# Ordering the two bias loads into the shared one-hot buffer behind the edge loops of a two-layer GNN kernel

A Trainium2 kernel in raw Bass, reviewed for correctness before it was run.

## The reference

~~~python
import numpy as np
import jax
import jax.numpy as jnp
def _softmax(x, axis=-1):
    return jax.nn.softmax(x, axis=axis)
def _gelu(x):
    return jax.nn.gelu(x, approximate=True)
def _silu(x):
    return jax.nn.silu(x)
def _sigmoid(x):
    return jax.nn.sigmoid(x)
def _layernorm(x, axis=-1, eps=1e-05):
    m = jnp.mean(x, axis=axis, keepdims=True)
    v = jnp.var(x, axis=axis, keepdims=True)
    return (x - m) / jnp.sqrt(v + eps)
def _scatter_add(tgt, idx, src, axis=0):
    return tgt.at[idx].add(src)
def _segment_sum(src, seg, n):
    return jax.ops.segment_sum(src, seg, n)
kernel_name = 'mk_gnn_resnorm_d2_gnn_r8_9a1a3d'
def setup_inputs(seed: int=0):
    np.random.seed(seed)
    _w = jnp.asarray
    def _rec_inputs():
        import jax
        import jax.numpy as jnp
        _gk = jax.random.key(seed)
        x = -0.0002117 + 1 * jax.random.normal(jax.random.fold_in(_gk, 1), (3125, 1024), jnp.float32)
        src = jax.random.randint(jax.random.fold_in(_gk, 2), (50000,), 0, 3125, jnp.int32)
        dst = jax.random.randint(jax.random.fold_in(_gk, 3), (50000,), 0, 3125, jnp.int32)
        _o = jnp.argsort(dst, stable=True)
        src = src[_o]
        dst = dst[_o]
        edge_weight = jax.random.uniform(jax.random.fold_in(_gk, 13), (50000,), jnp.float32, 0.0, 0.999994)
        return (x, src, dst, edge_weight)
    x, src, dst, edge_weight = _rec_inputs()
    def _L0_gnn_setup():
        import jax, jax.numpy as jnp
        import numpy as np
        N = 3125
        E = 50000
        H = 4
        C = 256
        D_IN = 1024
        NEG_SLOPE = 0.2
        key = jax.random.key(seed)
        k1, k2, k3, k4, k5, k6 = jax.random.split(key, 6)
        x = jax.random.normal(k1, (N, D_IN), dtype=jnp.float32)
        edge_index = jax.random.randint(k2, (2, E), 0, N, dtype=jnp.int64)
        scale = 1.0 / np.sqrt(D_IN)
        W = jax.random.normal(k3, (D_IN, H * C), dtype=jnp.float32) * scale
        att_src = jax.random.normal(k4, (H, C), dtype=jnp.float32) * 0.1
        att_dst = jax.random.normal(k5, (H, C), dtype=jnp.float32) * 0.1
        bias = jax.random.normal(k6, (H * C,), dtype=jnp.float32) * 0.01
        return {'x': x, 'edge_index': edge_index, 'W': W, 'att_src': att_src, 'att_dst': att_dst, 'bias': bias}
    _L0_gnn_all = _L0_gnn_setup()
    _L0_gnn_in = {k: v for k, v in _L0_gnn_all.items() if k in ('W', 'att_src', 'att_dst', 'bias')}
    del _L0_gnn_all
    def _L1_gnn_setup():
        import jax, jax.numpy as jnp
        import numpy as np
        N_NODES = 2048
        N_EDGES = 16384
        D = 1024
        key = jax.random.key(seed)
        k_x, k_w, k_W, k_s, k_d = jax.random.split(key, 5)
        x = jax.random.normal(k_x, (N_NODES, D), dtype=jnp.float32)
        edge_w = jax.random.uniform(k_w, (N_EDGES,), dtype=jnp.float32)
        W = jax.random.normal(k_W, (D, D), dtype=jnp.float32) * (1.0 / np.sqrt(D))
        b = jnp.zeros((D,), dtype=jnp.float32)
        src = jax.random.randint(k_s, (N_EDGES,), 0, N_NODES)
        dst = jax.random.randint(k_d, (N_EDGES,), 0, N_NODES)
        return {'x': x, 'edge_w': edge_w, 'W': W, 'b': b, 'src': src, 'dst': dst}
    _L1_gnn_all = _L1_gnn_setup()
    _L1_gnn_in = {k: v for k, v in _L1_gnn_all.items() if k in ('W', 'b')}
    del _L1_gnn_all
    return {'x': x, 'src': src, 'dst': dst, 'edge_weight': edge_weight, 'L0_gnn_W': _L0_gnn_in['W'], 'L0_gnn_att_src': _L0_gnn_in['att_src'], 'L0_gnn_att_dst': _L0_gnn_in['att_dst'], 'L0_gnn_bias': _L0_gnn_in['bias'], 'L1_gnn_W': _L1_gnn_in['W'], 'L1_gnn_b': _L1_gnn_in['b']}
def reference(x, src, dst, edge_weight, L0_gnn_W, L0_gnn_att_src, L0_gnn_att_dst, L0_gnn_bias, L1_gnn_W, L1_gnn_b):
    import jax
    import jax.numpy as jnp
    def _L0_gnn_ref(x, edge_index, W, att_src, att_dst, bias):
        import jax, jax.numpy as jnp
        import numpy as np
        N = 3125
        E = 50000
        H = 4
        C = 256
        D_IN = 1024
        NEG_SLOPE = 0.2
        xp = (x @ W).reshape(N, H, C)
        a_src = jnp.einsum('nhc,hc->nh', xp, att_src)
        a_dst = jnp.einsum('nhc,hc->nh', xp, att_dst)
        loops = jnp.arange(N, dtype=edge_index.dtype)
        src = jnp.concatenate([edge_index[0], loops])
        dst = jnp.concatenate([edge_index[1], loops])
        e = jax.nn.leaky_relu(a_src[src] + a_dst[dst], NEG_SLOPE)
        m = jax.ops.segment_max(e, dst, num_segments=N)
        ee = jnp.exp(e - m[dst])
        z = jax.ops.segment_sum(ee, dst, num_segments=N)
        alpha = ee / z[dst]
        msgs = xp[src] * alpha[:, :, None]
        out = jax.ops.segment_sum(msgs, dst, num_segments=N)
        out = out.reshape(N, H * C) + bias
        return jax.nn.relu(out)
    def _L1_gnn_ref(x, edge_w, W, b, src, dst):
        import jax, jax.numpy as jnp
        import numpy as np
        N_NODES = 2048
        N_EDGES = 16384
        D = 1024
        n = x.shape[0]
        ones = jnp.ones_like(edge_w)
        w_out = jax.ops.segment_sum(edge_w, src, num_segments=n)
        w_in = jax.ops.segment_sum(edge_w, dst, num_segments=n)
        c = edge_w * jax.lax.rsqrt(w_out[src] * w_in[dst])
        deg_out = jnp.clip(jax.ops.segment_sum(ones, src, num_segments=n), 1.0)
        deg_in = jnp.clip(jax.ops.segment_sum(ones, dst, num_segments=n), 1.0)
        xs = x * jax.lax.rsqrt(deg_out)[:, None]
        msg = xs[src] * c[:, None]
        agg = jax.ops.segment_sum(msg, dst, num_segments=n)
        agg = agg * jax.lax.rsqrt(deg_in)[:, None]
        return jax.nn.relu(agg @ W + b)
    edge_index = jnp.stack([src, dst])
    x = _layernorm(x + _L0_gnn_ref(x, edge_index, L0_gnn_W, L0_gnn_att_src, L0_gnn_att_dst, L0_gnn_bias), axis=-1)
    x = _layernorm(x + _L1_gnn_ref(x, edge_weight, L1_gnn_W, L1_gnn_b, src, dst), axis=-1)
    return x
_drawn_inputs = setup_inputs
def setup_inputs(seed=0):
    import zlib
    import numpy as np
    out = dict(_drawn_inputs(seed))
    spreads = {'L1_gnn_b': (0.0, 0.1)}
    factors = {'edge_weight': 8.0, 'L0_gnn_bias': 7.912, 'L1_gnn_W': 4.283}
    for name, (base, spread) in spreads.items():
        noise = np.random.default_rng([zlib.crc32(name.encode()), seed]).standard_normal(out[name].shape)
        drawn = base * np.exp(spread * noise) if base else spread * noise
        out[name] = jnp.asarray(drawn.astype(out[name].dtype))
    for name, factor in factors.items():
        out[name] = (out[name] * factor).astype(out[name].dtype)
    return out
~~~

## The kernel before

This version failed with a data race:

~~~text
RaceCondition: Single-core race (core 0)
WRITE(hots) without proper synchronization with prior op WRITE(hots) which is DVE instruction #3458, but this WRITE is only synchronized with DVE instructions through #3455. The current op is SDMA packets on HWDGE queue of SP (qSPDynamicHW) engines 0 (#112 on engine 0).
Prior Instruction I-3418 : DVE TensorScalarPtr out=[dt.float32@hots_set:[[2560, 128], [1, 128]]] in=[dt.float32@iota_f_set:[[256, 128], [1, 128]], dt.float32@relT_set:R[DVE_tmp_3423][[512, 128], [1, 1]]] op0=AluOpType.is_equal reverse0=False op1=AluOpType.bypass reverse1=False apply_transpose=False is_tensor_scalar_addr=False is_scalar_tensor_tensor=False is_tensor_tensor_scan=False negate_second_output=False 
Current Instruction I-222 :  SP DMACopy wait:S[rows_used0]>=224 out=[dt.float32@hots_set:[[2560, 1], [1, 1024]]] in=[dt.float32@bias0_set:[[1024, 1], [1, 1024]]] queue=qSPDynamicHW mode=Copy oob_is_err=True cce_op=AluOpType.bypass single_packet=False ant_dge_precooked=True  update:S[bias0_in]+=16
~~~

Parts that the change does not touch are left out, as marked.

~~~python
from contextlib import ExitStack
import concourse.bass as bass
from concourse import mybir
P = 128
N = 3125
NT = -(-N // P)
NP = NT * P
D = 1024
KT = D // P
H = 4
C = D // H
E = 50000
EB = 256
NB = -(-E // EB)
VISITS = NB + NT - 1
VPAD = 2 * P
G = VPAD // P
HALF = EB // P
TILES = VISITS * HALF
RING = 8
VPI = RING // HALF
ITERS = VISITS // VPI
ROW1 = D + 4
NV = 10
BIG = float(2.0 ** 100)
SLOPE = 0.2
EPS = 1e-5
XP_BANKS = ((0, 1), (2, 3), (5, 6))
assert VISITS % VPI == 0 and VISITS <= VPAD
ALU = mybir.AluOpType
ACT = mybir.ActivationFunctionType
AX = mybir.AxisListType
# ... lines 33 to 50 left out
        self.turn, self.at = turn, turn * 2 + slot
    def __add__(self, n):
        return self.at + n
    def __sub__(self, n):
        return self.at - n
    def __mul__(self, n):
        return self.at * n
def gnn_kernel(nc, xT, x, src_blocks, dst_blocks, w_blocks, W0, att_src, att_dst, bias0, W1, bias1, out):
    ctx = ExitStack()
    with ctx:
        def sb(name, shape, dt=F32):
            return ctx.enter_context(nc.sbuf_tensor(name, shape, dt))
        def sem(name):
            return ctx.enter_context(nc.semaphore(name))
        xp_dram = nc.dram_tensor("xp_rows", [NP, D], F32, kind="Internal").ap()
        as_dram = nc.dram_tensor("source_scores", [NP, H], F32, kind="Internal").ap()
        rel_dram = nc.dram_tensor("relative_dst", [VPAD, EB], BF16, kind="Internal").ap()
        x1_dram = nc.dram_tensor("x1_rows", [NP, ROW1], F32, kind="Internal").ap()
        psum = ctx.enter_context(nc.psum_tensor("psum", [P, 8, 512], F32))
        bank = [psum[:, i, :] for i in range(8)]
        def pair(b):
            return psum[:, 2 * b:2 * b + 2, :]
        sums = sb("sums", [P, NT * D])
        Wt = sb("Wt", [P, KT, D])
        rows = sb("rows", [P, RING * ROW1])
        vals = sb("vals", [P, (TILES + HALF) * NV])
        relT = sb("relT", [P, VPAD * HALF])
        srcT = sb("srcT", [P, VPAD * HALF], I32)
        hots = sb("hots", [P, 4, (1 + H) * P])
        iota_f = sb("iota_f", [P, EB])
        ident = sb("ident", [P, P])
        visit_no = sb("visit_no", [P, G])
        tab = sb("tab", [P, NT * 2 * H])
        nodesum = sb("nodesum", [P, NT * NV])
        tile_of = sb("tile_of", [1, VPAD], I32)
        fsrc = sb("fsrc", [P, NT])
        idx = sb("idx", [P, RING], I32)
        fdst = sb("fdst", [P, NT])
        zero1 = sb("zero1", [P, 1])
        valv = vals[:, :].rearrange("p (u k) -> p u k", k=NV)
        nodev = nodesum[:, :].rearrange("p (j k) -> p j k", k=NV)
        tabv = tab[:, :].rearrange("p (j k) -> p j k", k=2 * H)
        def cut(tensor, at, n):
            return tensor[:, at:at + n]
        xT_ring = [cut(rows, b * D, D).rearrange("p (k n) -> p k n", k=KT) for b in range(5)]
        xp_stage = [cut(rows, (5 + b) * D, D) for b in range(2)]
        row_ring = [cut(rows, q * ROW1, ROW1) for q in range(RING)]
        x_in = [cut(rows, b * D, D) for b in range(2)]
        xp_in = [cut(rows, (2 + b) * D, D) for b in range(2)]
        mix = [cut(rows, (4 + b) * D, D) for b in range(2)]
        x1_out = [cut(rows, 6 * D + b * ROW1, ROW1) for b in range(2)]
        agg = [cut(rows, b * D, D) for b in range(2)]
        aggT = [cut(rows, (2 + b) * D, D).rearrange("p (k n) -> p k n", k=KT) for b in range(2)]
        x1_in = [cut(rows, (6 + b) * D, D) for b in range(2)]
        hots_flat = hots[:, :, :].rearrange("p q c -> p (q c)")
        bias_at = hots_flat[:, 0:D]
        diag = [hots_flat[:, D + b * H * P:D + (b + 1) * H * P] for b in range(2)]
        spare = hots_flat[:, 2 * D:]
        r_self = spare[:, 0:NT * H]
        c_self = spare[:, 104:104 + (NT + 1) * H]
        t_self = spare[:, 208:208 + NT * H]
        stats = [spare[:, 312 + b * 20:312 + b * 20 + 12] for b in range(2)]
        moments = [spare[:, 312 + b * 20 + 12:312 + b * 20 + 14] for b in range(2)]
        spread = [spare[:, 312 + b * 20 + 14:312 + b * 20 + 16] for b in range(2)]
        ones1 = spare[0:1, 352:352 + P]
        place = [0]
        def take(n):
            at = place[0]
            place[0] += n
            assert place[0] <= NT * D
            return cut(sums, at, n)
        def take3(a, b):
            return take(a * b).rearrange("p (a b) -> p a b", a=a)
        ad_flat = take(TILES * 2 * H)
        adT = ad_flat.rearrange("p (u k) -> p u k", k=2 * H)
        att = ad_flat[:, 0:2 * H * C].rearrange("p (h c) -> p h c", c=C)
        dump = ad_flat[:, 2 * H * C:2 * H * C + 4 * C]
        wa = take3(KT, 2 * H)
        iota_i = take(EB).bitcast(I32)
        visit_i = take(G).bitcast(I32)
        ends_i = take(2 * NB).bitcast(I32)
        ends_t = take(2 * NB).bitcast(I32)
        ends_f = take(2 * NB)
        ones_row = take(EB)
        span = take(NB)
        endk = take(2 * NB)
        tmp_row = take(NB)
        tcount = take(G)
        mask = take(NB)
        ksel = take(G)
        jv = take(G)
        jv2 = take(G)
        j128 = take(G)
        block_i = take(G).bitcast(I32)
        dst_i = take3(G, EB).bitcast(I32)
        src_i = take3(G, EB).bitcast(I32)
        w_f = take3(G, EB)
        dst_f = take3(G, EB)
        src_f = take3(G, EB)
        rel_f = take3(G, EB)
        rel_c = take(G * EB // 2).bitcast(BF16).rearrange("p (g e) -> p g e", g=G)
        brk = take(2 * G * EB).rearrange("p (a g e) -> p a g e", a=2, g=G)
        pen = take(2 * G * EB).rearrange("p (a g e) -> p a g e", a=2, g=G)
        ends2 = take3(G, 2)
        shift = take(VPAD + 2)
        near = take(4 * G).rearrange("p (a g k) -> p a g k", a=2, g=G)
        lastT = take(VPAD * HALF)
        tab3 = take(NT * 3 * 2 * H // 2).bitcast(BF16).rearrange("p (j t k) -> p j t k", t=3, k=2 * H)
        res = take3(NT, 2 * H)
        asT = take((1 + VPAD * HALF // RING) * RING * H)
        seg = take(2 * H * G * EB).rearrange("p (a h g e) -> p a h g e", a=2, h=H, g=G)
        lo_i = take(VPAD * HALF).bitcast(I32)
        lo_f = take(VPAD * HALF)
        hi_f = take(VPAD * HALF)
        okT = take(VPAD * HALF)
        wokT = take(VPAD * HALF)
        tip = take(2 * G * H).rearrange("p (a g h) -> p a g h", a=2, g=G)
        rst = take(2 * G * H).rearrange("p (a g h) -> p a g h", a=2, g=G)
        rst_h = take3(2, VPAD)
        carry = take3(2, VPAD + 1)
        seed = take(2 * G * H).rearrange("p (a g h) -> p a g h", a=2, g=G)
        stage = [take(4 * H) for _ in range(2)]
        hist_f = take(4 * NT)
        zero50 = take(P)
        asT3 = asT.rearrange("p (u h) -> p u h", h=H)[:, RING:, :]
        seg_flat = seg.rearrange("p a h g e -> p (a h g e)")
        rel_bc = [seg_flat[:, b * 2 * EB:(b + 1) * 2 * EB].bitcast(BF16) for b in range(5)]
        hotT = [hots_flat[:, b * 2 * EB:(b + 1) * 2 * EB].bitcast(BF16) for b in range(5)]
        s = {}
        def S(name):
            if name not in s:
                s[name] = sem(name)
            return s[name]
        for name in """vector_order vector_passed pool_order pool_passed consts ends_in W0_in att_in xT_in0 xT_in1 xT_in2 xT_in3 xT_in4
            xT_scored block_ends_ready block_ends_spread blocks_known blocks_in tiles_ready tiles_turned
            rel_clamped rel_stored rel_bc0 rel_bc1 rel_bc2 rel_bc3 rel_bc4 tile_of_ready hotT_ready hotT_used
            spread_taken block_tips block_tips_turned tips_shifted tips_back wa_ready scores_out scores_stored
            edge_turned edge_taken node_parts src_index_ready xp_done xp_taken xp_copied xp_stored0 xp_stored1 W1_in
            index_copied scores_got0 scores_got1 source_scores_ready histo_ready histo_used histo_done histo_flags
            as_turned first_scan carry_turned carry_ready seeds_turned seg_ready seg_turned seg_taken exp_in exp_out
            weights_in0 sums_zero factors_in factors_out
            rows_in0 rows_in1 rows_in2 rows_in3 rows_in4 rows_in5 rows_in6 rows_in7
            rows_used0 rows_used1 hot_ready0 hot_ready1 scaled_v0 scaled_v1 scaled_a0 scaled_a1 sums_taken0 sums_taken1
            bias0_in bias1_in x_in0 x_in1 self_in self_out self_ready diag_ready mixed sums_read variance0 variance1
            deviation0 deviation1 x_free x1_ready x1_stored0 x1_stored1
            agg_ready agg_turned aggT_ready product_ready product_taken x1_free x1_in0 x1_in1 out_ready out_stored0 out_stored1
            dst_sq_in dst_sq_out sums_zero1""".split():
            S(name)
        v, a, pe, gp, sp = nc.vector, nc.scalar, nc.tensor, nc.gpsimd, nc.sync
        def by_tiles(eng, body):
            with eng.Fori(0, NT // 2) as i:
                body(Tile(i, 0), 0)
                body(Tile(i, 1), 1)
            body(NT - 1, 0)
        def turn_of(j, b):
            return (j - b) // 2 if isinstance(j, int) else j.turn
        def ahead(eng, body):
            with eng.Fori(0, (NT - 3) // 2) as i:
                body(Tile(i, 0), 0)
                body(Tile(i, 1), 1)
            body(NT - 3, 0)
        def by_visits(eng, body):
            with eng.Fori(0, ITERS) as i:
                for k in range(VPI):
                    body(i, k)
        block = ctx.enter_context(nc.Block())
        @block.sync
        def _(eng):
            with nc.allow_non_contiguous_dma(reason="two words of each block"):
                eng.dma_start(ends_i[0:1, 0:NB], dst_blocks[0:NB, 0:1].rearrange("b e -> e b")).then_inc(s["ends_in"], 16)
                eng.dma_start(ends_i[0:1, NB:2 * NB],
                              dst_blocks[0:NB, EB - 1:EB].rearrange("b e -> e b")).then_inc(s["ends_in"], 16)
            eng.dma_start(Wt[:, :, :], W0.rearrange("(k p) n -> p k n", p=P)).then_inc(s["W0_in"], 16)
            eng.dma_start(att[:, 0:H, :], att_src.unsqueeze(0).broadcast_to([P, H, C])).then_inc(s["att_in"], 16)
            eng.dma_start(att[:, H:2 * H, :], att_dst.unsqueeze(0).broadcast_to([P, H, C])).then_inc(s["att_in"], 16)
            xT_tiles = xT.rearrange("(k p) n -> p k n", p=P)
            with eng.Fori(0, NT // 5) as i:
                for b in range(5):
                    eng.wait_ge(s["xT_scored"], i * 5 + b + 1)
                    eng.dma_start(xT_ring[b], xT_tiles[:, :, bass.ds(i * (5 * P) + b * P, P)]).then_inc(s[f"xT_in{b}"], 16)
            eng.wait_ge(s["rel_clamped"], 1)
            eng.dma_start(rel_dram.rearrange("(g s) e -> s g e", g=G), rel_c).then_inc(s["rel_stored"], 16)
            eng.wait_ge(s["rel_stored"], 16)
            flat = rel_dram.rearrange("s e -> (s e)").unsqueeze(0)
            with eng.Fori(0, 11) as i:
                for b in range(5):
                    eng.wait_ge(s["hotT_ready"], i * 5 + b + 1)
                    eng.dma_start(rel_bc[b], flat[:, bass.ds(i * (5 * 4 * EB) + b * 4 * EB, 4 * EB)]
                                  .broadcast_to([P, 4 * EB])).then_inc(s[f"rel_bc{b}"], 16)
            for b in range(5):
                eng.wait_ge(s["xT_scored"], NT + b + 1)
                eng.dma_start(xT_ring[b], xT_tiles[:, :, b * P:(b + 1) * P]).then_inc(s[f"xT_in{b}"], 16)
            with eng.Fori(0, NT // 5 - 1) as i:
                for b in range(5):
                    eng.wait_ge(s["xp_done"], i * 10 + 2 * b + 2)
                    eng.dma_start(xT_ring[b], xT_tiles[:, :, bass.ds(i * (5 * P) + (5 + b) * P, P)]) \
                        .then_inc(s[f"xT_in{b}"], 16)
            eng.wait_ge(s["xp_done"], 2 * NT)
            eng.dma_start(Wt[:, :, :], W1.rearrange("(k p) n -> p k n", p=P)).then_inc(s["W1_in"], 16)
            eng.wait_ge(s["rows_used0"], VPI + VISITS)
            eng.dma_start(bias_at[0:1, :], bias0.unsqueeze(0)).then_inc(s["bias0_in"], 16)
            def load_x(j, b):
                eng.wait_ge(s["x_free"], j + 1)
                eng.dma_start(x_in[b], x[bass.ds(j * P, P), :]).then_inc(s[f"x_in{b}"], 16)
                eng.dma_start(xp_in[b], xp_dram[bass.ds(j * P, P), :]).then_inc(s[f"x_in{b}"], 16)
            by_tiles(eng, load_x)
            eng.wait_ge(s["rows_used1"], VPI + VISITS)
            eng.dma_start(bias_at, bias1.unsqueeze(0).broadcast_to([P, D])).then_inc(s["bias1_in"], 16)
            def load_x1(j, b):
                eng.wait_ge(s["x1_free"], j + 1)
                eng.dma_start(x1_in[b], x1_dram[bass.ds(j * P, P), 0:D]).then_inc(s[f"x1_in{b}"], 16)
            by_tiles(eng, load_x1)
        @block.gpsimd
        def _(eng):
            order = Tally(s["pool_order"])
            def passed(sem, value):
                eng.wait_ge(sem, value)
                eng.sem_inc(s["pool_passed"], 1)
            gp.iota(iota_i, pattern=[[1, EB]], base=0, channel_multiplier=0).then_inc(s["consts"], 1)
            gp.iota(visit_i, pattern=[[P, G]], base=0, channel_multiplier=1).then_inc(s["consts"], 1)
            eng.wait_ge(s["blocks_known"], 1)
            for g in range(G):
                off = bass.IndirectOffsetOnAxis(ap=block_i[:, g:g + 1], axis=0)
                for to, dram in ((dst_i, dst_blocks), (src_i, src_blocks), (w_f, w_blocks)):
                    gp.indirect_dma_start(to[:, g, :], None, dram, off).then_inc(s["blocks_in"], 16)
            eng.wait_ge(s["src_index_ready"], 1)
            eng.wait_ge(s["scores_stored"], 16)
            def gather_scores(half, i, first):
                if not first:
                    passed(s[f"scores_got{half}"], i * 64)
                    order.inc(gp.tensor_copy(asT[:, bass.ds(i * (RING * H) + half * 4 * H, 4 * H)], stage[half]))
                order.inc(gp.tensor_copy(idx[:, half * 4:half * 4 + 4], srcT[:, bass.ds(i * RING + half * 4, 4)]))
                passed(order.sem, order.value())
                for q in range(4):
                    gp.indirect_dma_start(stage[half][:, q * H:(q + 1) * H], None, as_dram,
                                          bass.IndirectOffsetOnAxis(ap=idx[:, half * 4 + q:half * 4 + q + 1], axis=0)) \
                        .then_inc(s[f"scores_got{half}"], 16)
            gather_scores(0, 0, True)
            gather_scores(1, 0, True)
            with eng.Fori(0, ITERS - 1) as i:
                order.enter(i, 4)
                gather_scores(0, i + 1, False)
                gather_scores(1, i + 1, False)
                order.leave(ITERS - 1)
            for half in range(2):
                eng.wait_ge(s[f"scores_got{half}"], 64 * ITERS)
                gp.tensor_copy(asT[:, ITERS * RING * H + half * 4 * H:ITERS * RING * H + half * 4 * H + 4 * H],
                               stage[half]).then_inc(s["source_scores_ready"], 1)
            def gather_rows(layer, table, width):
                def visit(i, k):
                    passed(s[f"rows_used{layer}"], i * VPI + k + 1)
                    order.inc(gp.tensor_copy(idx[:, k * 2:k * 2 + 2], srcT[:, bass.ds(i * RING + k * 2, 2)]))
                    passed(order.sem, order.value())
                    for q in (2 * k, 2 * k + 1):
                        gp.indirect_dma_start(row_ring[q][:, 0:width], None, table,
                                              bass.IndirectOffsetOnAxis(ap=idx[:, q:q + 1], axis=0)) \
                            .then_inc(s[f"rows_in{q}"], 16)
                with eng.Fori(0, ITERS) as i:
                    order.enter(i, VPI)
                    for k in range(VPI):
                        visit(i, k)
                    order.leave(ITERS)
            eng.wait_ge(s["xp_stored0"], 16 * NT * 3 // 5)
            eng.wait_ge(s["xp_stored1"], 16 * NT * 2 // 5)
            gather_rows(0, xp_dram, D)
            def store_x1(j, b):
                eng.wait_ge(s["sums_read"], j + 3)
                gp.tensor_copy(sums[:, bass.ds(j * D, D)], zero1[:, :].broadcast_to([P, D])).then_inc(s["sums_zero1"], 1)
                eng.wait_ge(s["x1_ready"], j + 1)
                gp.dma_start(x1_dram[bass.ds(j * P, P), :], x1_out[b]).then_inc(s[f"x1_stored{b}"], 16)
            by_tiles(eng, store_x1)
            eng.wait_ge(s["x1_stored0"], 16 * (NT - NT // 2))
            eng.wait_ge(s["x1_stored1"], 16 * (NT // 2))
            gather_rows(1, x1_dram, ROW1)
            def store_out(j, b):
                eng.wait_ge(s["out_ready"], j + 1)
                gp.dma_start(out[bass.ds(j * P, P), :], mix[b]).then_inc(s[f"out_stored{b}"], 16)
            with eng.Fori(0, NT // 2) as i:
                store_out(i * 2, 0)
                store_out(i * 2 + 1, 1)
            eng.wait_ge(s["out_ready"], NT)
            gp.dma_start(out[(NT - 1) * P:N, :], mix[0][0:N - (NT - 1) * P, :]).then_inc(s["out_stored0"], 16)
            eng.wait_ge(s["out_stored0"], 16 * (NT - NT // 2))
            eng.wait_ge(s["out_stored1"], 16 * (NT // 2))
        @block.tensor
        def _(eng):
            eng.wait_ge(s["block_ends_ready"], 1)
            pe.matmul(bank[5][:, 0:2 * NB], ones_row[0:1, 0:P], endk[0:1, :], start=True, stop=True) \
                .then_inc(s["block_ends_spread"], 1)
            eng.wait_ge(s["tiles_ready"], 1)
            for g in range(G):
                ins = pe.transpose(bank[6][0:1, g * P:(g + 1) * P], jv[:, g:g + 1], ident[:, :])
            ins.then_inc(s["tiles_turned"], 1)
            eng.wait_ge(s["block_tips"], 1)
            for g in range(G):
                ins = pe.transpose(bank[7][0:2, g * P:(g + 1) * P], ends2[:, g, :], ident[:, :])
            ins.then_inc(s["block_tips_turned"], 1)
            eng.wait_ge(s["tips_shifted"], 1)
            for side in range(2):
                for g in range(G):
                    ins = pe.transpose(bank[4][:, (side * G + g) * 2:(side * G + g) * 2 + 2],
                                       shift[0:2, g * P + 2 * side:g * P + 2 * side + P], ident[0:2, 0:2])
            ins.then_inc(s["tips_back"], 1)
            eng.wait_ge(s["edge_turned"], 1)
            for n, item in enumerate((src_f, rel_f, w_f, brk[:, 1])):
                for g in range(G):
                    for h2 in range(HALF):
                        ins = pe.transpose(bank[n][:, (g * HALF + h2) * P:(g * HALF + h2 + 1) * P],
                                           item[:, g, h2 * P:(h2 + 1) * P], ident[:, :])
                ins.then_inc(s["edge_taken"], 1)
            eng.wait_ge(s["wa_ready"], KT * 2 * H)
            with eng.Fori(0, NT // 5) as i:
                for b in range(5):
                    eng.wait_ge(s[f"xT_in{b}"], i * 16 + 16)
                    for k in range(KT):
                        ins = pe.matmul(bank[5][:, bass.ds(i * (5 * 2 * H) + b * 2 * H, 2 * H)], xT_ring[b][:, k, :],
                                        wa[:, k, :], start=(k == 0), stop=(k == KT - 1))
                    ins.then_inc(s["xT_scored"], 1)
            eng.wait_ge(s["node_parts"], 1)
            eng.wait_ge(s["tile_of_ready"], 1)
            eng.wait_ge(s["edge_taken"], 8)
            with eng.Fori(0, 11) as i:
                for b in range(5):
                    eng.wait_ge(s["hotT_ready"], i * 5 + b + 6)
                    eng.wait_ge(s["spread_taken"], i * 5 + b + 1)
                    for q in range(4):
                        j = eng.value_load(tile_of[0:1, bass.ds(i * 20 + b * 4 + q, 1)], min_val=0, max_val=NT - 1)
                        for h2 in range(HALF):
                            t = q * HALF + h2
                            ins = pe.matmul(bank[b][:, t * 24:(t + 1) * 24], hotT[b][:, t * P:(t + 1) * P],
                                            tab3.rearrange("p j t k -> p (j t k)")[:, bass.ds(j * 24, 24)],
                                            start=True, stop=True)
                    ins.then_inc(s["hotT_used"], 1)
            eng.wait_ge(s["spread_taken"], 5 + 55)
            with eng.Fori(0, NT // 5) as i:
                for b in range(5):
                    eng.wait_ge(s[f"xT_in{b}"], i * 16 + 16 * (NT // 5) + 16)
                    for c in range(2):
                        eng.wait_ge(s["xp_taken"], i * 10 + b * 2 + c + 1)
                        pb = bank[XP_BANKS[b % 3][c]]
                        for k in range(KT):
                            ins = pe.matmul(pb[:, :], xT_ring[b][:, k, :], Wt[:, k, c * 512:(c + 1) * 512],
                                            start=(k == 0), stop=(k == KT - 1))
                        ins.then_inc(s["xp_done"], 1)
            eng.wait_ge(s["histo_flags"], 1)
            pe.matmul(bank[4][:, 0:2 * NT], zero50[:, :], zero50[:, 0:2 * NT], start=True, stop=False, skip_group_check=True)
            with eng.Fori(0, ITERS) as i:
                for q in range(RING):
                    eng.wait_ge(s["histo_ready"], i * RING + q + 1)
                    pe.matmul(bank[4][:, 0:2 * NT], hots[:, q % 4, 0:P], hots[:, q % 4, P:P + 2 * NT], start=False,
                              stop=False, skip_group_check=True).then_inc(s["histo_used"], 1)
            pe.matmul(bank[4][:, 0:2 * NT], zero50[:, :], zero50[:, 0:2 * NT], start=False, stop=True,
                      skip_group_check=True).then_inc(s["histo_done"], 1)
            eng.wait_ge(s["source_scores_ready"], 2)
            eng.wait_ge(s["xp_taken"], 4 + 2 * NT)
            for h in range(H):
                for g in range(G):
                    for h2 in range(HALF):
                        u = asT3[:, g * P * HALF:(g + 1) * P * HALF, h].rearrange("p (s a) -> p s a", a=HALF)[:, :, h2]
                        ins = pe.transpose(bank[h][:, (g * HALF + h2) * P:(g * HALF + h2 + 1) * P], u, ident[:, :])
                ins.then_inc(s["as_turned"], 1)
            eng.wait_ge(s["first_scan"], 1)
            for side in range(2):
                for g in range(G):
                    pe.transpose(bank[5][0:H, side * VPAD + g * P:side * VPAD + (g + 1) * P], tip[:, side, g, :], ident[:, :])
                    ins = pe.transpose(bank[6][0:H, side * VPAD + g * P:side * VPAD + (g + 1) * P], rst[:, side, g, :],
                                       ident[:, :])
            ins.then_inc(s["carry_turned"], 1)
            eng.wait_ge(s["carry_ready"], 1)
            for side in range(2):
                for g in range(G):
                    ins = pe.transpose(bank[7][:, (side * G + g) * H:(side * G + g + 1) * H],
                                       carry[0:H, side, g * P + side:g * P + side + P], ident[0:H, 0:H])
            ins.then_inc(s["seeds_turned"], 1)
            for h in range(H):
                eng.wait_ge(s["seg_ready"], h + 1)
                for g in range(G):
                    for h2 in range(HALF):
                        ins = pe.transpose(bank[4 + h][:, (g * HALF + h2) * P:(g * HALF + h2 + 1) * P],
                                           seg[:, 0, h, g, h2 * P:(h2 + 1) * P], ident[:, :])
                ins.then_inc(s["seg_turned"], 1)
            def carry_rows(layer):
                def visit(i, k):
                    b = k % 2
                    eng.wait_ge(s[f"scaled_v{layer}"], i * VPI + k + 1)
                    eng.wait_ge(s[f"scaled_a{layer}"], i * VPI + k + 1)
                    eng.wait_ge(s[f"sums_taken{layer}"], i * VPI + k + 1)
                    for h2 in range(HALF):
                        q = 2 * k + h2
                        slot = q % 4
                        eng.wait_ge(s[f"rows_in{q}"], i * 16 + 16 * ITERS * layer + 16)
                        if layer == 0:
                            for h in range(H):
                                pe.matmul(psum[:, 2 * b + h // 2, (h % 2) * C:(h % 2 + 1) * C],
                                          hots[:, slot, (1 + h) * P:(2 + h) * P], row_ring[q][:, h * C:(h + 1) * C],
                                          start=(h2 == 0 and h % 2 == 0), stop=(h2 == 1), skip_group_check=True)
                            ins = pe.matmul(bank[4 + b][:, 0:NV], hots[:, slot, 0:P],
                                            vals[:, bass.ds(i * (RING * NV) + q * NV, NV)],
                                            start=(h2 == 0), stop=(h2 == 1))
                        else:
                            for c in range(2):
                                ins = pe.matmul(psum[:, 2 * b + c, :], hots[:, slot, P:2 * P],
                                                row_ring[q][:, c * 512:(c + 1) * 512], start=(h2 == 0), stop=(h2 == 1))
                    ins.then_inc(s[f"rows_used{layer}"], 1)
                by_visits(eng, visit)
            carry_rows(0)
            eng.wait_ge(s["bias0_in"], 16)
            eng.wait_ge(s["self_ready"], 1)
# ... lines 459 to 471 left out
            eng.wait_ge(s["W1_in"], 16)
            eng.wait_ge(s["sums_taken1"], 2 + VISITS)
            def turn_sums(j, b):
                eng.wait_ge(s["agg_ready"], j + 1)
# ... lines 476 to 495 left out
        def _(eng):
# ... lines 497 to 549 left out
            def scale1(i, k):
                eng.wait_ge(s["hot_ready1"], i * VPI + k + 1)
                for q in (2 * k, 2 * k + 1):
                    eng.wait_ge(s[f"rows_in{q}"], i * 16 + 16 * ITERS + 16)
# ... lines 554 to 562 left out
            def take_turned(j, b):
# ... lines 564 to 566 left out
                a.copy(aggT[b].rearrange("p k n -> p (k n)"), psum[:, 4:6, :].rearrange("p c n -> p (c n)")) \
                    .then_inc(s["aggT_ready"], 1)
            eng.wait_ge(s["sums_taken1"], 2 + VISITS)
            for j in range(2):
                scale_sums(j, j)
# ... lines 572 to 576 left out
        def _(eng):
# ... lines 578 to 647 left out
            def turned(n, to, width=1):
                eng.wait_ge(s["edge_taken"], n + 1)
                for g in range(G):
                    cnt = min(P, VISITS - g * P)
                    src = bank[n][:, g * HALF * P:(g + 1) * HALF * P].rearrange("p (a s) -> p s a", a=HALF)[:, 0:cnt, :]
                    dst = to[:, g * P * HALF:(g * P + cnt) * HALF].rearrange("p (s a) -> p s a", a=HALF)
# ... lines 654 to 740 left out
            for h in range(H):
                eng.wait_ge(s["seg_turned"], h + 1)
                for g in range(G):
                    cnt = min(P, VISITS - g * P)
                    src = bank[4 + h][:, g * HALF * P:(g + 1) * HALF * P].rearrange("p (a s) -> p s a", a=HALF)[:, 0:cnt, :]
                    u = slice(g * P * HALF, (g * P + cnt) * HALF)
# ... lines 747 to 764 left out
            def build(layer, i, k, n):
# ... lines 766 to 773 left out
                if layer == 0:
                    for h2 in range(HALF):
                        u, slot = i * RING + 2 * k + h2, (2 * k + h2) % 4
                        for h in range(2):
                            ins = v.tensor_scalar(hots[:, slot, (1 + h) * P:(2 + h) * P], iota_f[:, 0:P],
                                                  relT[:, bass.ds(u, 1)], vals[:, bass.ds(u * NV + h, 1)],
                                                  ALU.is_equal, ALU.mult)
                    ins.then_inc(s["scaled_v0"], 1)
            def take_sums(layer, i, k):
                n = i * VPI + k
# ... lines 784 to 792 left out
            def edge_loop(layer):
                build(layer, 0, 0, 0)
                with eng.Fori(0, ITERS) as i:
                    for k in range(VPI):
                        build(layer, i, k + 1, i * VPI + k + 1)
                        take_sums(layer, i, k)
                eng.wait_ge(s[f"sums_taken{layer}"], 2 + VISITS)
            eng.sem_inc(s["scaled_v1"], VISITS)
            edge_loop(0)
            tv = t_self.rearrange("p (j h) -> p j h", h=H)
# ... lines 803 to 878 left out
def kernel(x, src, dst, edge_weight, L0_gnn_W, L0_gnn_att_src, L0_gnn_att_dst, L0_gnn_bias, L1_gnn_W, L1_gnn_b):
# ... lines 880 to 897 left out
    args = {n: nc.dram_tensor(n, v.shape, mybir.dt.from_np(v.dtype), kind="ExternalInput").ap() for n, v in arrays.items()}
    out = nc.dram_tensor("out", (N, D), F32, kind="ExternalOutput").ap()
# ... lines 900 to 903 left out
~~~

## The change

The one-hot buffer `hots` is used again after each edge loop: its first 1024 columns become `bias_at`, which the sync engine fills by DMA. The edge loop builds one visit ahead, so the Vector engine makes one more pair of one-hot tiles than the Tensor engine consumes, and `rows_used` does not cover that last build. The change makes the sync engine also wait for the final build of each layer, through `scaled_v0` for layer 0 and `hot_ready1` for layer 1, before it loads `bias0` and `bias1`.

~~~diff
--- before.py
+++ after.py
@@ -247,15 +247,17 @@
                         .then_inc(s[f"xT_in{b}"], 16)
             eng.wait_ge(s["xp_done"], 2 * NT)
             eng.dma_start(Wt[:, :, :], W1.rearrange("(k p) n -> p k n", p=P)).then_inc(s["W1_in"], 16)
             eng.wait_ge(s["rows_used0"], VPI + VISITS)
+            eng.wait_ge(s["scaled_v0"], VISITS + 1)
             eng.dma_start(bias_at[0:1, :], bias0.unsqueeze(0)).then_inc(s["bias0_in"], 16)
             def load_x(j, b):
                 eng.wait_ge(s["x_free"], j + 1)
                 eng.dma_start(x_in[b], x[bass.ds(j * P, P), :]).then_inc(s[f"x_in{b}"], 16)
                 eng.dma_start(xp_in[b], xp_dram[bass.ds(j * P, P), :]).then_inc(s[f"x_in{b}"], 16)
             by_tiles(eng, load_x)
             eng.wait_ge(s["rows_used1"], VPI + VISITS)
+            eng.wait_ge(s["hot_ready1"], VISITS + 1)
             eng.dma_start(bias_at, bias1.unsqueeze(0).broadcast_to([P, D])).then_inc(s["bias1_in"], 16)
             def load_x1(j, b):
                 eng.wait_ge(s["x1_free"], j + 1)
                 eng.dma_start(x1_in[b], x1_dram[bass.ds(j * P, P), 0:D]).then_inc(s[f"x1_in{b}"], 16)
~~~

## The check

The check is the build for the chip, then a run in the instruction-level simulator with its race detector on. The run must end, and the outputs must be finite and agree with the reference within bounds. The ways it can end:

A. it passes
B. a data race: two accesses to the same memory (SBUF, PSUM or DRAM) that nothing orders, a PSUM bank conflict among them
C. a semaphore race: a wait that different increments can meet, or an increment or clear that is not ordered with a wait and can change what the wait sees
D. deadlock or hang: instructions wait on each other for ever, whether the build finds the cycle, the simulator stops, or the run times out
E. NaN or inf turns up in an output or on the way
F. wrong values: finite, but they differ from the reference by more than the check allows
G. a read of memory that was never written or still holds another tile's data, or an access out of bounds
H. the build refuses the kernel: no space, an operand or instruction that the hardware rules do not allow, or a check of the builder such as low-precision accumulation
I. the chip stops the program with an error

## The review, before the run

**The reported race.** NB = 196, NT = 25, VISITS = 220, VPI = 4 and ITERS = 55. `edge_loop` calls `build(layer, 0, 0, 0)` once and `build(layer, i, k + 1, ...)` 220 times, so there are 221 builds for 220 visits. The last has i = 54 and k + 1 = 4, giving slots (8 + h2) % 4 = 0 and 1, which are columns 0 to 1279 of `hots_flat`. `bias_at` is columns 0 to 1023, so they overlap. `rows_used0 >= 224` covers only the 220 consumed visits. The report fits: DVE is ordered through #3455 (plausibly the end of build 219), and #3458 is a one-hot write of build 220.

**Layer 0 wait.** In `build`, `ins.then_inc(s["scaled_v0"], 1)` sits on the last of the four scaled writes, once per build, for a total of 221. PE waits on the same semaphore with `i * VPI + k + 1`, so a pre-increment would break PE and is unlikely. `VISITS + 1` = 221 is therefore exactly the last build. The detector orders DVE as a prefix, so both one-hots and all four scaled tiles of that build are covered.

**Layer 1 wait.** `scaled_v1` would be useless here, because `eng.sem_inc(s["scaled_v1"], VISITS)` raises it up front. `hot_ready1` is the right choice. `scale1` waits `i * VPI + k + 1` before touching both tiles of a visit, so it must count one per build, 221 in all. The scaled DVE writes are under `if layer == 0`, so no DVE write to `hots` should follow that increment within a layer 1 build. The increment itself is in omitted lines.

**Other users of `bias_at`.**
- PE reads of `hots` end before `rows_used{layer}` reaches 224.
- ACT's scaled tiles are ordered through `scaled_a{layer}`, then PE, then `rows_used`.
- The `bias0` DMA is consumed by PE after `bias0_in >= 16`.
- `diag[0]` starts at column 1024 and also overlaps slot 1 of the extra build. If ACT writes it, it needs data DVE produces after `edge_loop(0)`. This looks ordered, but the lines are omitted.

**Deadlock.** Build 220 needs slots last used by visit 218, which does not depend on anything that the sync queue issues behind the new wait. The failed run had already executed one of build 220's one-hot writes without any sync-engine help from behind the `rows_used0` wait. Layer 1 gathers depend on Pool, `x1_stored` and `x_in`, all issued before the second new wait. No cycle appears.

**Semaphore race.** Both semaphores appear to be raised by DVE alone. The new waits are monotone `wait_ge` at the final total, and nothing clears them.

**Row buffers after the loops.** `x_in`, `xp_in` and `x1_in` alias `row_ring`. The sync engine loads them after `rows_used` = 224, which follows PE's waits on every `rows_in{q}`. `xp_dram` and `x1_dram` reads are ordered through the gathers, since Pool first waits for `xp_stored` or `x1_stored` (13 × 16 and 12 × 16). `store_x1` clears `sums` after `sums_read >= j + 3` and raises `sums_zero1`. No wait on it is shown.

**Extra build operands.** It reads u = 440 and 441. `relT` has 512 columns and `vals` has 442 groups, so it is in bounds. Any stale value stays in tiles that no matmul reads.

**PSUM and shapes.** Layer 0 sets `start` only for h even at h2 = 0, so the second head in a bank finds cleared bits and overwrites, as the Trainium skill's PSUM page describes. The last output tile stores 3125 − 3072 = 53 rows.

**Least trust.** The failed run stopped at the `bias0` load, so it gives no evidence about the self-loop phase, layer 1 or the final normalisation. Several of their handshakes (`x_free`, `x1_free`, `diag_ready`, `product_taken`) are in omitted lines. A second race there is the main alternative, followed by a value error.

Chances: A 64%, B 17%, C 3%, D 3%, E 2%, F 7%, G 2%, H 1%, I 1%.

Forecast: A.

## The result

The version passed the check.

## Why

**What the two runs decide.** The version before stopped with a race at the `bias0` DMA. The version after passed, and it differs only by two waits. The first wait removes the reported race. The earlier run did not get past that DMA, so whether the second wait was needed is not run.

**The extra build.** NB = 196 and NT = 25 give VISITS = 220. `edge_loop` calls `build(layer, 0, 0, 0)` and then `build(layer, i, k + 1, i * VPI + k + 1)` 220 times, so builds run from 0 to 220. The Tensor engine consumes only 0 to 219. For build 220 the expression `(2 * k + h2) % 4` with k = 4 gives slots 0 and 1, which start at columns 0 and 640. `bias_at` is columns 0 to 1023.

**Why the old wait was too weak.** `rows_used0` reaches 224 after the Tensor engine's visit 219. That visit waits for `scaled_v0` at 220, which build 219 supplies, and nothing in it asks for build 220. The report agrees: the DMA was ordered only through DVE #3455, while the clash was #3458, an `is_equal` write. Placing #3458 in build 220 fits the code, but part of `build` is left out.

**Layer 0 after the change.** `ins.then_inc(s["scaled_v0"], 1)` stands on the last scaled write of a build, so, if build is its only source, 221 is reached only by build 220. That is the value in `eng.wait_ge(s["scaled_v0"], VISITS + 1)`. A threshold of `VISITS` would be met by build 219 and add no ordering. One of `VISITS + 2` would never be met, if build is the only source. Neither was run.

**Layer 1 after the change.** The scaled write on the Vector engine stands under `if layer == 0`, and `eng.sem_inc(s["scaled_v1"], VISITS)` raises `scaled_v1` in advance. A wait on it at 220 would prove nothing, and one at 221 would hang unless a left-out line raised it again. `hot_ready1` appears to be the count that follows the one-hot writes: `scale1` waits for `i * VPI + k + 1` before using a visit. Its increment is in left-out lines, but the run ended, so it reached 221. The stake here is wider, because the `bias1` load writes all 128 partitions while `bias0` writes one.

**No new cycle.** The sync queue now waits for build 220. Before the first new wait it has already issued the W1 load, and `load_x` comes after. In the printed lines neither layer's build waits on a later sync DMA. The run ended, so no cycle exists.

**Other accesses to `bias_at`.** The Tensor engine's reads of `hots` in each edge loop end before `rows_used{layer}` reaches 224. Each of its visits also waits on `scaled_a{layer}`, which covers scaled tiles made elsewhere for visits 0 to 219. If ACT also scaled build 220, neither new wait would order it. ACT's loops are left out, and the pass shows only that no such race was reported.

**Not settled.** The self-loop phase, the normalisation and the final product lie largely in left-out lines. The pass shows that they work, but not which lines make them work.

## On a chip

No chip run is shown. The Trainium skill's PSUM page says that an increment attached to an engine instruction fires on completion, and its DMA page says that the issuing sequencer performs the wait before dispatch, so the ordering through `scaled_v0` should carry over; the increment of `hot_ready1` is not printed. Timing and numeric agreement on silicon rest on nothing shown.

## The review in hindsight

The review was right. The deciding step was the count "221 builds for 220 visits", joined to the finding that `VISITS + 1` is "exactly the last build" on a semaphore incremented at the end of each build. It also saw that "`scaled_v1` would be useless here", which is why layer 1 needs a different semaphore.

One detail is off. It gives "13 × 16 and 12 × 16" for `xp_stored` or `x1_stored`. Those are the `x1_stored` values; `16 * NT * 3 // 5` and `16 * NT * 2 // 5` are 240 and 160, or 15 × 16 and 10 × 16. The slip does not bear on the forecast. The review's remark that `diag[0]` "overlaps slot 1 of the extra build" is right: the slot reaches column 1279 and `diag[0]` starts at 1024, though the scaled Vector writes printed for layer 0 end at column 1023.

It stated as fact that the failed run had executed a write of build 220. That is a sound inference from the report, but the lines that would prove it are left out.

## What to carry to other kernels

When a loop builds one step ahead and does not skip the last build, its producer runs once more than its consumer, so a consumer's count alone does not show that the buffer is free. Before a DMA reuses such a buffer, check that it is ordered behind the consumers' last reads and also behind the last write of every producing engine, and work out each count from the calls. Check each layer or branch separately: the semaphore that tracks the writes in one may have a counterpart in another that is raised in advance.
